# A change to a kernel

A Trainium2 kernel in Tile. Each change is traced through the code before it is run; then its result is given, and at the end why.

## The inputs

From the reference program:

~~~python
kernel_name = 'mk_seq_postln_d2_jaxref_r8_359c28'
~~~

The reference program's inputs, by name, type and shape:

~~~text
L0_attn_x: float32 [4, 512, 256]
L0_attn_Wq: float32 [256, 256]
L0_attn_Wk: float32 [256, 256]
L0_attn_Wv: float32 [256, 256]
L0_attn_Wp: float32 [256, 256]
L0_attn_bp: float32 [256]
L0_ffn_router_w: float32 [256, 8]
L0_ffn_router_b: float32 [8]
L0_ffn_expert_w: float32 [8, 256, 256]
L0_ffn_expert_b: float32 [8, 256]
L0_ffn_out_w: float32 [256, 256]
L0_ffn_out_b: float32 [256]
L1_attn_w_q: float32 [256, 2048]
L1_attn_w_kv: float32 [256, 1024]
L1_attn_w_dense: float32 [2048, 256]
L1_ffn_router_w: float32 [8, 256]
L1_ffn_w1: float32 [1024, 256]
L1_ffn_b1: float32 [1024]
L1_ffn_w2: float32 [256, 1024]
L1_ffn_b2: float32 [256]
~~~

## The kernel

This version passes the check below. Parts that the changes do not touch are left out, as marked.

~~~python
from contextlib import ExitStack
import concourse.bass as bass
import concourse.tile as tile
from concourse import mybir
from concourse._compat import with_exitstack
F32 = mybir.dt.float32
F32R = mybir.dt.float32r
BF16 = mybir.dt.bfloat16
U32 = mybir.dt.uint32
AF = mybir.ActivationFunctionType
ALU = mybir.AluOpType
AX = mybir.AxisListType
PSUM = bass.MemoryType.PSUM
DRAM = bass.MemoryType.DRAM
P = 128
NB = 4
T = 512
E = 256
NT = NB * T
NTILE = NT // P
H0 = 16
D0 = 16
NE = 8
H1 = 16
G1 = 4
FF = 1024
CAP = 64
EPS = 1e-5
NEG = -3.0e38
SC0 = 0.25
SC1 = 128.0 ** -0.5
def split(nc, hi, lo, src):
    nc.scalar.copy(hi, src)
    nc.vector.tensor_tensor(lo, src, hi.bitcast(F32), ALU.subtract)
def split_sb(nc, hi, lo, src):
    nc.vector.tensor_copy(hi, src)
    nc.vector.tensor_tensor(lo, src, hi.bitcast(F32), ALU.subtract)
@with_exitstack
def kernel_body(
    ctx: ExitStack,
    tc: tile.TileContext,
    x, xT, wqkvT, wpT, bp,
    rw0, rb0, ew, eb, ow, ob,
    wq, wkv, wd,
    rw1T, w1T, b1c, w2T, b2,
    ident_d, maskT_d, mask1_d, blk_d, sel_d, tri_d, iota_d,
    out,
):
    nc = tc.nc
    PE, ACT, DVE, POOL, SP = nc.tensor, nc.scalar, nc.vector, nc.gpsimd, nc.sync
    cp = ctx.enter_context(tc.tile_pool(name="cp", bufs=1))
    lnp = ctx.enter_context(tc.tile_pool(name="lnp", bufs=2))
    dr = ctx.enter_context(tc.tile_pool(name="dr", bufs=2, space=DRAM))
    ident = cp.tile([P, P], F32, name="ident")
    SP.dma_start(ident, ident_d)
    identb = cp.tile([P, P], BF16, name="identb")
    DVE.tensor_copy(identb, ident)
    maskT = cp.tile([P, P], BF16, name="maskT")
    mask1 = cp.tile([P, 2, P], BF16, name="mask1")
    blk = cp.tile([64, T], BF16, name="blk")
    sel = cp.tile([64, 2, P], BF16, name="sel")
    tri = cp.tile([P, P], BF16, name="tri")
    onesb = cp.tile([P, P], BF16, name="onesb")
    DVE.memset(onesb, 1.0)
    iota = cp.tile([P, NE], F32, name="iota")
    SP.dma_start(iota, iota_d[None, :].to_broadcast([P, NE]))
    half = cp.tile([P, 4], F32, name="half")
    POOL.memset(half, -0.5)
    with tc.tile_pool(name="cst", bufs=1) as st:
        m0 = st.tile([P, P], F32, name="m0")
        m1 = st.tile([P, P], F32, name="m1")
        bk = st.tile([64, T], F32, name="bk")
        se = st.tile([64, 2, P], F32, name="se")
        tr = st.tile([P, P], F32, name="tr")
        SP.dma_start(m0, maskT_d)
        SP.dma_start(m1, mask1_d)
        SP.dma_start(bk, blk_d)
        SP.dma_start(se, sel_d)
        SP.dma_start(tr, tri_d)
        DVE.tensor_copy(maskT, m0)
        DVE.tensor_copy(mask1[:, 0, :], m1)
        DVE.tensor_copy(mask1[:, 1, :], m1)
        DVE.tensor_copy(blk, bk)
        DVE.tensor_copy(sel, se)
        DVE.tensor_copy(tri, tr)
    X = cp.tile([P, NTILE, E], F32, name="X")
    R = [cp.tile([P, 2, 4, 16], F32, name=f"R{i}") for i in range(2)]
    for r in R:
        DVE.memset(r, NEG)
    def bcast(src, n, pool, name):
        t = pool.tile([P, n], F32, name=name)
        SP.dma_start(t, src[None, :].to_broadcast([P, n]))
        return t
    def layernorm(b, src, dst, tag):
        st = lnp.tile([P, 4, 6], F32, tag="st", name=f"st{tag}{b}")
        mv = lnp.tile([P, 4, 2], F32, tag="mv", name=f"mv{tag}{b}")
        rs = lnp.tile([P, 4], F32, tag="rs", name=f"rs{tag}{b}")
        for t in range(4):
            DVE.bn_stats(st[:, t, :], src[:, t, :])
            DVE.bn_aggr(mv[:, t, :], st[:, t, :])
        POOL.tensor_scalar(rs, mv[:, :, 1], EPS, 0.0, ALU.add, ALU.add)
        POOL.tensor_tensor(rs, rs, half, ALU.pow)
        for t in range(4):
            DVE.tensor_scalar(dst[:, t, :], src[:, t, :], mv[:, t, 0:1], rs[:, t:t + 1],
                              ALU.subtract, ALU.mult)
    def transpose_batch(b, xh, xl, psp, tag):
        for c in range(2):
            ps = psp.tile([P, T], F32, tag=tag, name=f"tp{b}{c}")
            for t in range(4):
                PE.transpose(ps[:, t * P:(t + 1) * P], X[:, 4 * b + t, c * P:(c + 1) * P], ident)
            split(nc, xh[:, c, :], xl[:, c, :], ps)
    def mm3(ps, lh, ll, rh, rl, start, stop):
        PE.matmul(ps, lh, rh, start=start, stop=False)
        PE.matmul(ps, lh, rl, start=False, stop=False)
        PE.matmul(ps, ll, rh, start=False, stop=stop)
    def shift_rows(r, rtp, tag, zp, name):
        r2 = zp.tile([P, 32], F32, tag="r2", name=f"r2{name}")
        DVE.tensor_reduce(r2.rearrange("p (h k) -> p h k", h=2),
                          r.rearrange("p h s k -> p h k s"), AX.X, ALU.max)
        rt = rtp.tile([P, T], F32, tag=tag, name=f"rt{name}")
        PE.transpose(rt[0:32, 0:P], r2, ident)
        mn = zp.tile([32, 32], F32, tag="mn", name=f"mn{name}")
        DVE.tensor_reduce(mn, rt[0:32, 0:P].rearrange("p (q i) -> p i q", i=32), AX.X, ALU.max, negate=True)
        mb = zp.tile([64, 32], BF16, tag="mb", name=f"mb{name}")
        DVE.tensor_copy(mb[0:32, :], mn)
        DVE.tensor_tensor(mb[32:64, :], mn, mb[0:32, :], ALU.subtract)
        z = zp.tile([64, T], BF16, tag="z", name=f"z{name}")
        DVE.tensor_tensor(z.rearrange("p (k i) -> p k i", i=32), blk.rearrange("p (k i) -> p k i", i=32),
                          mb[:, None, :].to_broadcast([64, 16, 32]), ALU.mult)
        return z
    with ExitStack() as s0:
        wp0 = s0.enter_context(tc.tile_pool(name="wp0", bufs=1))
        wqh = wp0.tile([P, 2, 768], F32R, name="wqh")
        wql = wp0.tile([P, 2, 768], F32R, name="wql")
        wph = wp0.tile([P, 2, E], F32R, name="wph")
        wpl = wp0.tile([P, 2, E], F32R, name="wpl")
        with tc.tile_pool(name="wst0", bufs=1) as st:
            a = st.tile([P, 2, 768], F32, name="wa")
            SP.dma_start(a, wqkvT.rearrange("(c p) n -> p c n", p=P))
            split(nc, wqh, wql, a)
            a = st.tile([P, 2, E], F32, name="wb")
            SP.dma_start(a, wpT.rearrange("(c p) n -> p c n", p=P))
            split(nc, wph, wpl, a)
        bpb = bcast(bp, E, wp0, "bpb")
        zz = wp0.tile([2, 2048], F32, name="zz")
        DVE.memset(zz, 0.0)
        QS = [wp0.tile([P, 2048], F32R, name=f"QS{i}") for i in range(3)]
        KS = [wp0.tile([P, 2048], F32R, name=f"KS{i}") for i in range(3)]
        for i in range(3):
            POOL.memset(QS[i].bitcast(F32), 0.0)
            POOL.memset(KS[i].bitcast(F32), 0.0)
            POOL.memset(KS[i][64:66, :].bitcast(F32), 1.0)
        QR = wp0.tile([48, H0, P], F32, name="QR")
        KR = wp0.tile([48, H0, P], F32, name="KR")
        Vt = [wp0.tile([P, 64, 32], F32, name=f"Vt{i}") for i in range(2)]
        for v in Vt:
            DVE.memset(v[:, :, D0:], 1.0)
        ap = s0.enter_context(tc.tile_pool(name="ap0", bufs=1))
        a2 = s0.enter_context(tc.tile_pool(name="ap02", bufs=2))
        pp = s0.enter_context(tc.tile_pool(name="pp0", bufs=7))
        psm = s0.enter_context(tc.tile_pool(name="psm0", bufs=2, space=PSUM))
        pss = s0.enter_context(tc.tile_pool(name="pss0", bufs=3, space=PSUM))
        psw = s0.enter_context(tc.tile_pool(name="psw0", bufs=2, space=PSUM))
        psv = s0.enter_context(tc.tile_pool(name="psv0", bufs=1, space=PSUM))
        scrs = {}
        pts = {}
        rms = {}
        cts = {}
        def stageA(b):
            xt = ap.tile([P, 2, T], F32, tag="xt", name=f"xt{b}")
            SP.dma_start(xt, xT[:, b * T:(b + 1) * T].rearrange("(c p) t -> p c t", p=P))
            SP.dma_start(X[:, 4 * b:4 * b + 4, :],
                         x[b * T:(b + 1) * T, :].rearrange("(t p) e -> p t e", p=P))
            xh = ap.tile([P, 2, T], F32R, tag="xh", name=f"xh{b}")
            xl = ap.tile([P, 2, T], F32R, tag="xl", name=f"xl{b}")
            split(nc, xh, xl, xt)
            yield
            scr = dr.tile([4, 2 * P, T], F32, tag="scr", name=f"scr{b}")
            for wi in range(2):
                for c in range(2):
                    ps = psw.tile([P, T], F32, tag="w", name=f"qk{b}{wi}{c}")
                    col = wi * E + c * P
                    for k in range(2):
                        mm3(ps, wqh[:, k, col:col + P], wql[:, k, col:col + P],
                            xh[:, k, :], xl[:, k, :], k == 0, k == 1)
                    hl = ap.tile([P, 2, T], F32R, tag="hl", name=f"hl{b}{wi}{c}")
                    split(nc, hl[:, 0, :], hl[:, 1, :], ps)
                    SP.dma_start(scr[2 * wi:2 * wi + 2, c * P:(c + 1) * P, :].rearrange("w p t -> p w t"),
                                 hl.bitcast(F32))
                    yield
            scrs[b] = (scr, xh, xl)
        def stageV(b):
            _, xh, xl = scrs[b]
            vs = ap.tile([P, 4, E], F32, tag="vs", name=f"vs{b}")
            for t2 in range(2):
                ps = psw.tile([P, T], F32, tag="w", name=f"v{b}{t2}")
                for tt in range(2):
                    t = 2 * t2 + tt
                    for k in range(2):
                        mm3(ps[:, tt * E:(tt + 1) * E], xh[:, k, t * P:(t + 1) * P], xl[:, k, t * P:(t + 1) * P],
                            wqh[:, k, 2 * E:], wql[:, k, 2 * E:], k == 0, k == 1)
                ACT.copy(vs[:, 2 * t2:2 * t2 + 2, :].rearrange("p t e -> p (t e)"), ps)
                yield
            vd = dr.tile([T, E], F32, tag="vd", name=f"vd{b}")
            SP.dma_start(vd.rearrange("(t p) e -> p t e", p=P), vs)
            SP.dma_start(Vt[b % 2][:, :, 0:D0],
                         vd.rearrange("(k r) (c d) -> (r c) k d", r=8, d=D0))
            for t in range(4):
                POOL.tensor_tensor(X[:, 4 * b + t, :], X[:, 4 * b + t, :], bpb, ALU.add)
            yield
        def load_raw(g):
            scr = scrs[g // 4][0]
            cols = slice(P * (g % 4), P * (g % 4) + P)
            for dst, ks in ((QR, (0, 1, 0)), (KR, (2, 2, 3))):
                for r, k in enumerate(ks):
                    SP.dma_start(dst[16 * r:16 * r + 16, :, :],
                                 scr[k, :, cols].rearrange("(c d) t -> d c t", d=D0))
        def relay(g):
            for dst, src in ((QS[g % 3], QR), (KS[g % 3], KR)):
                POOL.tensor_scalar(dst[0:48, :].rearrange("p (t c) -> p t c", c=16),
                                   src.rearrange("p c t -> p t c"), 1.0, 0.0, ALU.mult, ALU.add)
            SP.dma_start(QS[g % 3][64:66, :].bitcast(F32), zz)
        def maxpass(n):
            g, i = n // 4, n % 4
            q, k = QS[g % 3], KS[g % 3]
            if i == 0:
                rms[g] = a2.tile([P, 4, 4], F32, tag="rm", name=f"rm{g}")
            rm = rms[g]
            qb = lambda j: q[:, T * i + P * j:T * i + P * j + P]
            kb = lambda m: k[:, T * i:T * i + m]
            def red(j, src):
                DVE.tensor_reduce(rm[:, i, j:j + 1], src, AX.X, ALU.max, negate=True)
            a = psm.tile([P, T], F32, tag="m", name=f"ma{n}")
            PE.matmul(a, qb(3), kb(512), start=True, stop=False)
            PE.matmul(a[:, 384:512], identb, maskT, start=False, stop=True)
            red(3, a)
            a = psm.tile([P, T], F32, tag="m", name=f"mb{n}")
            PE.matmul(a[:, 0:384], qb(2), kb(384), start=True, stop=False)
            PE.matmul(a[:, 256:384], identb, maskT, start=False, stop=True)
            red(2, a[:, 0:384])
            a = psm.tile([P, T], F32, tag="m", name=f"mc{n}")
            PE.matmul(a[:, 0:256], qb(1), kb(256), start=True, stop=True, skip_group_check=True)
            PE.matmul(a[:, 256:512], qb(0), kb(256), start=False, stop=True, skip_group_check=True)
            PE.matmul(a[:, 128:256], identb, maskT, start=False, stop=True, skip_group_check=True)
            PE.matmul(a[:, 256:384], identb, maskT, start=False, stop=True, skip_group_check=True)
            red(1, a[:, 0:256])
            red(0, a[:, 256:384])
        def chain(g):
            rt = psw.tile([P, T], F32, tag="w", name=f"rt{g}")
            PE.transpose(rt[0:16, 0:P], rms[g].rearrange("p h k -> p (h k)"), ident)
            hl = a2.tile([16, 2, P], F32R, tag="mhl", name=f"mhl{g}")
            split(nc, hl[:, 0, :], hl[:, 1, :], rt[0:16, 0:P])
            for w in range(2):
                SP.dma_start(QS[g % 3][64 + w:65 + w, :].bitcast(F32).rearrange("o (h t) -> o h t", t=P),
                             hl[:, w, :].bitcast(F32))
        def scores0(n):
            g, i = n // 4, n % 4
            q, k = QS[g % 3], KS[g % 3]
            kk = lambda j: k[:, T * i + P * j:T * i + P * j + P]
            qq = lambda j: q[:, T * i + P * j:T * i + T]
            pt = pp.tile([P, 1280], F32, tag="pt", name=f"pt{n}")
            pts[n] = pt
            A = pss.tile([P, T], F32, tag="s", name=f"A{n}")
            PE.matmul(A, kk(0), qq(0), start=True, stop=False)
            PE.matmul(A[:, 0:P], identb, mask1[:, 0, :], start=False, stop=True)
            ACT.activation(pt[:, 0:512], A, AF.Exp, scale=SC0)
            B = pss.tile([P, T], F32, tag="s", name=f"B{n}")
            PE.matmul(B[:, 0:384], kk(1), qq(1), start=True, stop=False)
            PE.matmul(B[:, 0:P], identb, mask1[:, 0, :], start=False, stop=True)
            ACT.activation(pt[:, 512:896], B[:, 0:384], AF.Exp, scale=SC0)
            C = pss.tile([P, T], F32, tag="s", name=f"C{n}")
            PE.matmul(C[:, 0:256], kk(3), qq(2), start=True, stop=True, skip_group_check=True)
            PE.matmul(C[:, 256:512], kk(2), qq(2), start=False, stop=True, skip_group_check=True)
            PE.matmul(C[:, 128:384], identb, mask1.rearrange("p a q -> p (a q)"), start=False, stop=True,
                      skip_group_check=True)
            ACT.activation(pt[:, 896:1280], C[:, 128:512], AF.Exp, scale=SC0)
        OFF0 = (0, 512, 1024, 896)
        pvs = {}
        def pv0(g, j):
            b, hq = g // 4, g % 4
            if j == 0:
                pvs[g] = psv.tile([P, T], F32, tag="pv", name=f"pv{g}")
            pv = pvs[g]
            n = T - P * j
            for i in range(4):
                PE.matmul(pv[32 * i:32 * i + 32, P * j:T], Vt[b % 2][:, 16 * hq + 4 * i + j, :],
                          pts[4 * g + i][:, OFF0[j]:OFF0[j] + n],
                          start=(j == 0), stop=(j == 3), tile_position=(0, 32 * i))
            if j == 3:
                u = a2.tile([P, T], F32, tag="u", name=f"u{g}")
                ACT.copy(u, pv)
                if hq == 0:
                    cts[b] = (a2.tile([P, 2, T], F32, tag="ct", name=f"ct{b}"),
                              dr.tile([H0, T], F32, tag="sd", name=f"sd{b}"))
                ct, sd = cts[b]
                for i in range(4):
                    r = 16 * ((4 * hq + i) % 8)
                    SP.dma_start(ct[r:r + 16, hq // 2, :], u[32 * i:32 * i + 16, :])
                SP.dma_start(sd[4 * hq:4 * hq + 4, :], u[16::32, :])
        ctx_s = {}
        def stageC(b, c):
            ct, sd = cts[b]
            rc = a2.tile([P, 32], F32, tag="rc", name=f"rc{b}{c}")
            SP.dma_start(rc, sd[8 * c:8 * c + 8, :].rearrange("h (a f) -> (h a) f", f=32))
            yield
            yield
            DVE.reciprocal(rc, rc)
            rd = dr.tile([8, T], F32, tag="rd", name=f"rd{b}{c}")
            SP.dma_start(rd.rearrange("h (a f) -> (h a) f", f=32), rc)
            rb = a2.tile([P, T], F32, tag="rb", name=f"rb{b}{c}")
            SP.dma_start(rb, rd[:, None, :].to_broadcast([8, 16, T]))
            yield
            yield
            yield
            if c == 0:
                ctx_s[b] = (ap.tile([P, 2, T], F32R, tag="nh", name=f"nh{b}"),
                            ap.tile([P, 2, T], F32R, tag="nl", name=f"nl{b}"))
            nh, nl = ctx_s[b]
            POOL.tensor_tensor(ct[:, c, :], ct[:, c, :], rb, ALU.mult)
            split(nc, nh[:, c, :], nl[:, c, :], ct[:, c, :])
            yield
            if c == 0:
                return
            for t2 in range(2):
                ps = psw.tile([P, T], F32, tag="w", name=f"wp{b}{t2}")
                for tt in range(2):
                    t = 2 * t2 + tt
                    for k in range(2):
                        mm3(ps[:, tt * E:(tt + 1) * E], nh[:, k, t * P:(t + 1) * P], nl[:, k, t * P:(t + 1) * P],
                            wph[:, k, :], wpl[:, k, :], k == 0, k == 1)
                xs = X[:, 4 * b + 2 * t2:4 * b + 2 * t2 + 2, :].rearrange("p t e -> p (t e)")
                DVE.tensor_tensor(xs, xs, ps, ALU.add)
                yield
            layernorm(b, X[:, 4 * b:4 * b + 4, :], X[:, 4 * b:4 * b + 4, :], "a")
            yield
        fillA, fillC = [], []
        def step(q):
            while q:
                try:
                    next(q[0])
                    return True
                except StopIteration:
                    q.pop(0)
            return False
        NH = NB * H0
        for st_ in (stageA(0), stageV(0)):
            for _ in st_:
                pass
        for n in range(-12, NH + 4):
            if (n + 8) % 4 == 0 and 0 <= n + 8 < NH:
                relay((n + 8) // 4)
            if (n + 12) % 4 == 0 and n + 12 < NH:
                g = (n + 12) // 4
                if g % 4 == 0 and g > 0:
                    while step(fillA):
                        pass
                load_raw(g)
                if g % 4 == 1 and g // 4 + 1 < NB:
                    fillA.append(stageA(g // 4 + 1))
            if 0 <= n + 6 < NH:
                maxpass(n + 6)
                if (n + 6) % 4 == 3:
                    chain((n + 6) // 4)
            if n >= 4:
                pv0(n // 4 - 1, n % 4)
            if 0 <= n < NH:
                scores0(n)
            if n >= 4 and n % 16 == 4 and n // 16 + 1 < NB:
                fillA.append(stageV(n // 16 + 1))
            step(fillA)
            if n >= 4:
                g = n // 4 - 1
                if n % 4 == 3 and g % 2 == 1:
                    fillC.append(stageC(g // 4, (g % 4) // 2))
            step(fillC)
        while step(fillC):
            pass
    def top2(L, pool, tag):
        mx = pool.tile([P, 4, 8], F32, tag="mx", name=f"mx{tag}")
        ix = pool.tile([P, 4, 8], U32, tag="ix", name=f"ix{tag}")
        for t in range(4):
            DVE.max(mx[:, t, :], L[:, t, :])
            DVE.max_index(ix[:, t, :], mx[:, t, :], L[:, t, :])
        ixf = pool.tile([P, 4, 2], F32, tag="ixf", name=f"ixf{tag}")
        DVE.tensor_copy(ixf, ix[:, :, 0:2])
        oh = pool.tile([P, 2, 4, NE], F32, tag="oh", name=f"oh{tag}")
        for k in range(2):
            DVE.tensor_tensor(oh[:, k], iota[:, None, :].to_broadcast([P, 4, NE]),
                              ixf[:, :, k:k + 1].to_broadcast([P, 4, NE]), ALU.is_equal)
        return mx, oh
    def router(b, xh, xl, rh, rl, psp, tag):
        ps = psp.tile([P, T], F32, tag=tag, name=f"ro{b}")
        for t in range(4):
            for k in range(2):
                mm3(ps[:, t * NE:(t + 1) * NE], xh[:, k, t * P:(t + 1) * P], xl[:, k, t * P:(t + 1) * P],
                    rh[:, k, :], rl[:, k, :], k == 0, k == 1)
        return ps[:, 0:4 * NE].rearrange("p (t e) -> p t e", e=NE)
    with ExitStack() as s1:
        wp1 = s1.enter_context(tc.tile_pool(name="wp1", bufs=1))
        ewh = wp1.tile([P, 2, NE, E], F32R, name="ewh")
        ewl = wp1.tile([P, 2, NE, E], F32R, name="ewl")
        owh = wp1.tile([P, 2, E], F32R, name="owh")
        owl = wp1.tile([P, 2, E], F32R, name="owl")
        rwh = wp1.tile([P, 2, NE], F32R, name="rwh")
        rwl = wp1.tile([P, 2, NE], F32R, name="rwl")
        ebr = wp1.tile([65, NE * E], BF16, name="ebr")
        with tc.tile_pool(name="wst1", bufs=2) as st:
            for c in range(2):
                a = st.tile([P, NE, E], F32, tag="ea", name=f"ea{c}")
                SP.dma_start(a, ew[:, c * P:(c + 1) * P, :].rearrange("e p o -> p e o"))
                split_sb(nc, ewh[:, c], ewl[:, c], a)
            a = st.tile([P, 2, E], F32, tag="oa", name="oa")
            SP.dma_start(a, ow.rearrange("(c p) n -> p c n", p=P))
            split_sb(nc, owh, owl, a)
            a = st.tile([P, 2, NE], F32, tag="ra", name="ra")
            SP.dma_start(a, rw0.rearrange("(c p) n -> p c n", p=P))
            split_sb(nc, rwh, rwl, a)
            a = st.tile([65, NE * E], F32, tag="eb", name="eba", bufs=1)
# ... lines 419 to 430 left out
        w2 = s1.enter_context(tc.tile_pool(name="wk1", bufs=2))
        psb = s1.enter_context(tc.tile_pool(name="ps1", bufs=4, space=PSUM))
        for b in range(NB):
            xh = w2.tile([P, 2, T], F32R, tag="xh", name=f"fxh{b}")
            xl = w2.tile([P, 2, T], F32R, tag="xl", name=f"fxl{b}")
            transpose_batch(b, xh, xl, psb, "t")
            L = w2.tile([P, 4, NE], F32, tag="L", name=f"L{b}")
# ... lines 438 to 440 left out
            g = w2.tile([P, 2, 4], F32, tag="g", name=f"g{b}")
# ... lines 442 to 448 left out
            gate = w2.tile([P, 4, NE], F32, tag="gate", name=f"gate{b}")
            DVE.tensor_tensor(gate, oh[:, 0], oh[:, 1], ALU.add)
            comb = w2.tile([P, 4, E], F32, tag="comb", name=f"comb{b}")
            for t in range(4):
                POOL.tensor_tensor(X[:, 4 * b + t, :], X[:, 4 * b + t, :], obb, ALU.add)
                for e2 in range(NE // 2):
                    ps = psb.tile([P, T], F32, tag="e", name=f"ex{b}{t}{e2}")
# ... lines 456 to 460 left out
                    ge = w2.tile([P, 2, E], F32, tag="ge", name=f"ge{b}{t}{e2}", bufs=3)
# ... lines 462 to 469 left out
            ch = w2.tile([P, 2, T], F32R, tag="ch", name=f"ch{b}")
            cl = w2.tile([P, 2, T], F32R, tag="cl", name=f"cl{b}")
            for c in range(2):
                ps = psb.tile([P, T], F32, tag="t", name=f"ct{b}{c}")
# ... lines 474 to 476 left out
            for t2 in range(2):
                ps = psb.tile([P, T], F32, tag="e", name=f"oo{b}{t2}")
# ... lines 479 to 486 left out
    with ExitStack() as s2:
        wp2 = s2.enter_context(tc.tile_pool(name="wp2", bufs=1))
        wqh = wp2.tile([P, 2, H1 * P], F32R, name="wq1h")
        wql = wp2.tile([P, 2, H1 * P], F32R, name="wq1l")
        wkh = wp2.tile([P, 2, 2 * G1 * P], F32R, name="wkh")
        wkl = wp2.tile([P, 2, 2 * G1 * P], F32R, name="wkl")
        wdh = wp2.tile([P, H1, E], F32R, name="wdh")
        wdl = wp2.tile([P, H1, E], F32R, name="wdl")
        with tc.tile_pool(name="wst2", bufs=2) as st:
            for c in range(2):
                a = st.tile([P, 2048], F32, tag="a", name=f"qa{c}")
                SP.dma_start(a, wq[c * P:(c + 1) * P, :])
                split_sb(nc, wqh[:, c], wql[:, c], a)
            a = st.tile([P, 2048], F32, tag="a", name="kva")
# ... lines 501 to 503 left out
            for c in range(2):
                a = st.tile([P, 2048], F32, tag="a", name=f"da{c}")
# ... lines 506 to 508 left out
        ones32 = wp2.tile([P, 32], F32, name="ones32")
        DVE.memset(ones32, 1.0)
        w1 = s2.enter_context(tc.tile_pool(name="w12", bufs=1))
        w2 = s2.enter_context(tc.tile_pool(name="w22", bufs=2))
        zp = s2.enter_context(tc.tile_pool(name="zp2", bufs=2))
        psc = s2.enter_context(tc.tile_pool(name="psc2", bufs=1, space=PSUM))
        psw = s2.enter_context(tc.tile_pool(name="psw2", bufs=3, space=PSUM))
        st = {}
        def proj_batch(b):
            xh = w1.tile([P, 2, T], F32R, tag="xh", name=f"axh{b}")
            xl = w1.tile([P, 2, T], F32R, tag="xl", name=f"axl{b}")
            transpose_batch(b, xh, xl, psw, "w")
            st["x", b] = (xh, xl)
        def proj_v(b, g2):
            xh, xl = st["x", b]
            v = w2.tile([P, 4, 2 * P], F32, tag="v", name=f"v1{b}{g2}")
            c0 = 512 + 2 * P * g2
            for t2 in range(2):
                ps = psw.tile([P, T], F32, tag="w", name=f"vp{b}{g2}{t2}")
# ... lines 528 to 534 left out
        def proj_k(b, g):
            xh, xl = st["x", b]
            kh = w2.tile([P, T], F32R, tag="kh", name=f"kh{b}{g}")
            kl = w2.tile([P, T], F32R, tag="kl", name=f"kl{b}{g}")
            ps = psw.tile([P, T], F32, tag="w", name=f"kp{b}{g}")
            for k in range(2):
                mm3(ps, wkh[:, k, g * P:(g + 1) * P], wkl[:, k, g * P:(g + 1) * P],
                    xh[:, k, :], xl[:, k, :], k == 0, k == 1)
            split(nc, kh, kl, ps)
            st["k", b, g] = (kh, kl)
        def proj_q(p):
# ... lines 546 to 553 left out
            qh = w2.tile([P, 2, T], F32R, tag="qh", name=f"qh{p}")
            ql = w2.tile([P, 2, T], F32R, tag="ql", name=f"ql{p}")
            for i in range(2):
                h = 4 * g + 2 * hp + i
                ps = psw.tile([P, T], F32, tag="w", name=f"qp{p}{i}")
# ... lines 559 to 563 left out
        def scores1(p, r):
# ... lines 565 to 567 left out
            bk = [psc.tile([P, T], F32, tag=f"S{i}", name=f"S{p}{i}") for i in range(5)]
            def s3(o, j, q, start, stop):
                kj = slice(P * j, P * (j + 1))
                PE.matmul(o, kh[:, kj], q(qh), start=start, stop=True, skip_group_check=True)
                PE.matmul(o, kh[:, kj], q(ql), start=False, stop=True, skip_group_check=True)
                PE.matmul(o, kl[:, kj], q(qh), start=False, stop=True, skip_group_check=True)
            def tm(o, i_, n_, last=True):
                PE.matmul(o, identb, mask1 if n_ == 2 else mask1[:, 0, :], start=False, stop=True,
                          skip_group_check=True)
            def red(o, i_):
                DVE.tensor_reduce(o, i_, AX.X, ALU.max, apply_transpose=True)
# ... lines 579 to 594 left out
        def exp1(p, bk, z):
            pt = w2.tile([P, 5, T], F32, tag="pt", name=f"p1{p}", bufs=3)
            def sh(o, i, c0, c1):
                PE.matmul(o, sel[:, i, :], z[:, c0:c1], start=False, stop=True, skip_group_check=True)
# ... lines 599 to 609 left out
            return pt
        def chunks(pt, i):
            return [
                (0, 0, 512, pt[:, i, :]),
                (1, 256, 512, pt[:, 2, 256 * i:256 * i + 256]),
                (1, 128, 256, pt[:, 3, P * i:P * i + P]),
                (3, 384, 512, pt[:, 3, 256 + P * i:256 + P * i + P]),
                (2, 256, 512, pt[:, 4, 256 * i:256 * i + 256]),
            ]
        def pv1(p, i):
            b, g = p // 8, (p // 2) % 4
            pt = st["p", p]
            v = st["v", b, g // 2]
            ps = psw.tile([P, T], F32, tag="w", name=f"pv{p}{i}")
            cs = chunks(pt, i)
            for n, (j, c0, c1, src) in enumerate(cs):
                PE.matmul(ps[:, c0:c1], v[:, j, (g % 2) * P:(g % 2 + 1) * P], src, start=(n == 0), stop=(n == 4))
            if (p % 2, i) == (0, 0):
                st["u", p // 2] = w2.tile([P, 4, T], F32, tag="u", name=f"u{p}")
            ACT.copy(st["u", p // 2][:, 2 * (p % 2) + i, :], ps)
        def sums1(gi):
            ps = psw.tile([P, T], F32, tag="w", name=f"sm{gi}")
# ... lines 632 to 637 left out
            sb = w1.tile([P, T], F32, tag="sb", name=f"sb{gi}")
            ACT.copy(sb, ps)
            sd = dr.tile([4, T], F32, tag="sd1", name=f"sd1{gi}")
            SP.dma_start(sd, sb[0::32, :])
            rc = zp.tile([P, 16], F32, tag="rc", name=f"rc1{gi}")
            SP.dma_start(rc, sd.rearrange("h (a f) -> (h a) f", f=16))
            st["rc", gi] = rc
        def recip1(gi):
            rc = st["rc", gi]
            DVE.reciprocal(rc, rc)
            rd = dr.tile([4, T], F32, tag="rd1", name=f"rd1{gi}")
            SP.dma_start(rd.rearrange("h (a f) -> (h a) f", f=16), rc)
            rb = w1.tile([P, 4, T], F32R, tag="rb", name=f"rb1{gi}")
            SP.dma_start(rb.bitcast(F32).rearrange("p h t -> p (h t)"),
                         rd.rearrange("h t -> (h t)")[None, :].to_broadcast([P, 4 * T]))
            st["rb", gi] = rb
        def dense1(gi, part):
            b, g = gi // 4, gi % 4
            if part == 0:
                u, rb = st["u", gi], st["rb", gi]
                nh = w1.tile([P, 4, T], F32R, tag="nh", name=f"nh1{gi}")
# ... lines 659 to 666 left out
            ps = psw.tile([P, T], F32, tag="w", name=f"dn{gi}{t2}")
# ... lines 668 to 676 left out
        NP = 32
# ... lines 678 to 701 left out
    with ExitStack() as s3:
        wp3 = s3.enter_context(tc.tile_pool(name="wp3", bufs=1))
        w1h = wp3.tile([P, 2, FF], F32R, name="w1h")
        w1l = wp3.tile([P, 2, FF], F32R, name="w1l")
        w2h = wp3.tile([P, 8, E], F32R, name="w2h")
        w2l = wp3.tile([P, 8, E], F32R, name="w2l")
        rwh = wp3.tile([P, 2, NE], F32R, name="rw1h")
        rwl = wp3.tile([P, 2, NE], F32R, name="rw1l")
        with tc.tile_pool(name="wst3", bufs=1) as st3:
            a = st3.tile([P, 2, FF], F32, name="w1a")
            SP.dma_start(a, w1T.rearrange("(c p) n -> p c n", p=P))
            split_sb(nc, w1h, w1l, a)
            a = st3.tile([P, 8, E], F32, name="w2a")
            SP.dma_start(a, w2T.rearrange("(c p) n -> p c n", p=P))
            split_sb(nc, w2h, w2l, a)
            a = st3.tile([P, 2, NE], F32, name="rwa")
            SP.dma_start(a, rw1T.rearrange("(c p) n -> p c n", p=P))
            split_sb(nc, rwh, rwl, a)
        b1s = wp3.tile([P, 8], F32, name="b1s")
        SP.dma_start(b1s, b1c)
        b2b = bcast(b2, E, wp3, "b2b")
        wk = s3.enter_context(tc.tile_pool(name="wk3", bufs=2))
        wk1 = s3.enter_context(tc.tile_pool(name="wk31", bufs=1))
        psb = s3.enter_context(tc.tile_pool(name="ps3", bufs=4, space=PSUM))
        xs = []
        oha = wk1.tile([P, 2, NTILE, NE], F32, name="oha")
        ohb = wk1.tile([P, 2, NTILE, NE], BF16, name="ohb")
        pr = wk1.tile([P, 2, NTILE], F32, name="pr")
        for b in range(NB):
            xh = wk1.tile([P, 2, T], F32R, tag=f"xh{b}", name=f"gxh{b}")
            xl = wk1.tile([P, 2, T], F32R, tag=f"xl{b}", name=f"gxl{b}")
            transpose_batch(b, xh, xl, psb, "t")
            xs.append((xh, xl))
            L = wk.tile([P, 4, NE], F32, tag="L", name=f"L1{b}")
# ... lines 736 to 741 left out
            s = wk.tile([P, 4], F32, tag="s", name=f"s{b}")
# ... lines 743 to 747 left out
        NG = 2 * NTILE
        ohbf = ohb.rearrange("p k t e -> p (k t e)")
        pw = psb.tile([P, T], F32, tag="t", name="pw")
        PE.matmul(pw[:, 0:NG * NE], tri, ohbf, start=True, stop=True)
        pt_ = psb.tile([P, T], F32, tag="t", name="ptot")
        PE.matmul(pt_[:, 0:NG * NE], onesb, ohbf, start=True, stop=True)
        pa = [wk1.tile([P, NG, NE], F32, name=f"pfx{i}") for i in range(2)]
# ... lines 755 to 768 left out
        kp = wk1.tile([P, 2, NTILE], F32, name="kp")
        DVE.tensor_reduce(kp.rearrange("p k t -> p (k t)"), pos, AX.X, ALU.add)
        DVE.tensor_tensor(kp, kp, pr, ALU.mult)
        wt = wk1.tile([P, NTILE], F32, name="wt")
        DVE.tensor_tensor(wt, kp[:, 0, :], kp[:, 1, :], ALU.add)
        for b in range(NB):
            xh, xl = xs[b]
            gh = wk1.tile([P, 8, T], F32R, tag="gh", name=f"gh{b}")
            gl = wk1.tile([P, 8, T], F32R, tag="gl", name=f"gl{b}")
            for f in range(8):
                ps = psb.tile([P, T], F32, tag="e", name=f"h1{b}{f}")
# ... lines 780 to 782 left out
                ge = wk.tile([P, T], F32, tag="ge", name=f"ge1{b}{f}")
                ACT.activation(ge, ps, AF.Gelu, bias=b1s[:, f:f + 1])
                split_sb(nc, gh[:, f, :], gl[:, f, :], ge)
            for t2 in range(2):
                ps = psb.tile([P, T], F32, tag="e", name=f"o1{b}{t2}")
# ... lines 788 to 792 left out
                y = wk.tile([P, 2, E], F32, tag="y", name=f"y{b}{t2}")
# ... lines 794 to 799 left out
            o = wk.tile([P, 4, E], F32, tag="o", name=f"o{b}")
            layernorm(b, X[:, 4 * b:4 * b + 4, :], o, "d")
            SP.dma_start(out[b * T:(b + 1) * T, :].rearrange("(t p) e -> p t e", p=P), o)
_OUTS = [((2048, 256), 'float32')]
# ... lines 804 to 807 left out
    kk = np.arange(128)
    q = np.arange(128)
    neg = np.float32(-1.0e37)
    mask1 = np.where(kk[:, None] > q[None, :], neg, np.float32(0))
# ... lines 812 to 829 left out
def kernel(**inputs):
# ... lines 831 to 837 left out
    for n, a in enumerate(_layout(inputs)):
        a = _np.ascontiguousarray(a)
        arrays[f"in_{n}_dram"] = a
        args.append(nc.dram_tensor(f"in_{n}_dram", a.shape, _mybir.dt.from_np(a.dtype), kind="ExternalInput").ap())
    for i, (shape, dtype) in enumerate(_OUTS):
        dt = _mybir.dt.from_np(_np.dtype(dtype))
        args.append(nc.dram_tensor(f"out_{i}_dram", shape, dt, kind="ExternalOutput").ap())
# ... lines 845 to 849 left out
~~~

## The check

Each version is built for the chip and then run in the instruction-level simulator with its race detector on. The run must end, and the outputs must be finite and agree with the reference within bounds. A version can fail by a data race, a semaphore race, a deadlock, NaN or inf, wrong values, a read of memory that it has not written, or a refusal by the build. The simulator fills memory that was never written with NaN and refuses most reads of bytes that still belong to an earlier tile. Tile gives a tile its slot at its first write; tiles of one tag take their slots in the order in which the code first writes them, while other ready work may be reordered; a deadlock over slots is found when the kernel is built.

## Change 1, to the kernel above

~~~diff
--- before.py
+++ after.py
@@ -52,32 +52,31 @@
     lnp = ctx.enter_context(tc.tile_pool(name="lnp", bufs=2))
     dr = ctx.enter_context(tc.tile_pool(name="dr", bufs=2, space=DRAM))
     ident = cp.tile([P, P], F32, name="ident")
-    SP.dma_start(ident, ident_d)
     identb = cp.tile([P, P], BF16, name="identb")
-    DVE.tensor_copy(identb, ident)
-    maskT = cp.tile([P, P], BF16, name="maskT")
+    maskT = cp.tile([P, T], BF16, name="maskT")
     mask1 = cp.tile([P, 2, P], BF16, name="mask1")
     blk = cp.tile([64, T], BF16, name="blk")
     sel = cp.tile([64, 2, P], BF16, name="sel")
     tri = cp.tile([P, P], BF16, name="tri")
     onesb = cp.tile([P, P], BF16, name="onesb")
-    DVE.memset(onesb, 1.0)
     iota = cp.tile([P, NE], F32, name="iota")
-    SP.dma_start(iota, iota_d[None, :].to_broadcast([P, NE]))
     half = cp.tile([P, 4], F32, name="half")
-    POOL.memset(half, -0.5)
-    with tc.tile_pool(name="cst", bufs=1) as st:
-        m0 = st.tile([P, P], F32, name="m0")
-        m1 = st.tile([P, P], F32, name="m1")
-        bk = st.tile([64, T], F32, name="bk")
-        se = st.tile([64, 2, P], F32, name="se")
-        tr = st.tile([P, P], F32, name="tr")
+    def consts(st):
+        SP.dma_start(ident, ident_d)
+        POOL.memset(half, -0.5)
+        DVE.memset(onesb, 1.0)
+        DVE.memset(maskT, 0.0)
+        m0, m1, tr = st[:, 0:128], st[:, 128:256], st[:, 256:384]
+        bk = st[0:64, 384:896]
+        se = st[0:64, 896:1152].rearrange("p (a q) -> p a q", a=2)
         SP.dma_start(m0, maskT_d)
         SP.dma_start(m1, mask1_d)
         SP.dma_start(bk, blk_d)
         SP.dma_start(se, sel_d)
         SP.dma_start(tr, tri_d)
-        DVE.tensor_copy(maskT, m0)
+        SP.dma_start(iota, iota_d[None, :].to_broadcast([P, NE]))
+        POOL.tensor_copy(identb, ident)
+        DVE.tensor_copy(maskT[:, 384:512], m0)
         DVE.tensor_copy(mask1[:, 0, :], m1)
         DVE.tensor_copy(mask1[:, 1, :], m1)
         DVE.tensor_copy(blk, bk)
@@ -130,52 +129,43 @@
         return z
     with ExitStack() as s0:
         wp0 = s0.enter_context(tc.tile_pool(name="wp0", bufs=1))
-        wqh = wp0.tile([P, 2, 768], F32R, name="wqh")
-        wql = wp0.tile([P, 2, 768], F32R, name="wql")
         wph = wp0.tile([P, 2, E], F32R, name="wph")
         wpl = wp0.tile([P, 2, E], F32R, name="wpl")
-        with tc.tile_pool(name="wst0", bufs=1) as st:
-            a = st.tile([P, 2, 768], F32, name="wa")
-            SP.dma_start(a, wqkvT.rearrange("(c p) n -> p c n", p=P))
-            split(nc, wqh, wql, a)
-            a = st.tile([P, 2, E], F32, name="wb")
-            SP.dma_start(a, wpT.rearrange("(c p) n -> p c n", p=P))
-            split(nc, wph, wpl, a)
-        bpb = bcast(bp, E, wp0, "bpb")
-        zz = wp0.tile([2, 2048], F32, name="zz")
+        zz = wp0.tile([2, P], F32, name="zz")
         DVE.memset(zz, 0.0)
-        QS = [wp0.tile([P, 2048], F32R, name=f"QS{i}") for i in range(3)]
-        KS = [wp0.tile([P, 2048], F32R, name=f"KS{i}") for i in range(3)]
-        for i in range(3):
-            POOL.memset(QS[i].bitcast(F32), 0.0)
-            POOL.memset(KS[i].bitcast(F32), 0.0)
-            POOL.memset(KS[i][64:66, :].bitcast(F32), 1.0)
+        NBUF = 4
+        QS = [wp0.tile([P, 2048], F32R, name=f"QS{i}") for i in range(NBUF)]
+        KS = [wp0.tile([P, 2048], F32R, name=f"KS{i}") for i in range(NBUF)]
         QR = wp0.tile([48, H0, P], F32, name="QR")
         KR = wp0.tile([48, H0, P], F32, name="KR")
         Vt = [wp0.tile([P, 64, 32], F32, name=f"Vt{i}") for i in range(2)]
-        for v in Vt:
-            DVE.memset(v[:, :, D0:], 1.0)
-        ap = s0.enter_context(tc.tile_pool(name="ap0", bufs=1))
+        junk = wp0.tile([P, T], BF16, name="junk")
         a2 = s0.enter_context(tc.tile_pool(name="ap02", bufs=2))
         pp = s0.enter_context(tc.tile_pool(name="pp0", bufs=7))
         psm = s0.enter_context(tc.tile_pool(name="psm0", bufs=2, space=PSUM))
         pss = s0.enter_context(tc.tile_pool(name="pss0", bufs=3, space=PSUM))
         psw = s0.enter_context(tc.tile_pool(name="psw0", bufs=2, space=PSUM))
         psv = s0.enter_context(tc.tile_pool(name="psv0", bufs=1, space=PSUM))
+        sa = ExitStack()
+        ap = sa.enter_context(tc.tile_pool(name="apA", bufs=1))
+        wqh = ap.tile([P, 2, 768], F32R, name="wqh")
+        wql = ap.tile([P, 2, 768], F32R, name="wql")
         scrs = {}
+        vds = {}
         pts = {}
         rms = {}
         cts = {}
+        def load_x(b):
+            xt = ap.tile([P, 2, T], F32, tag="xt", name=f"xt{b}", bufs=2)
+            SP.dma_start(xt, xT[:, b * T:(b + 1) * T].rearrange("(c p) t -> p c t", p=P))
+            return xt
         def stageA(b):
-            xt = ap.tile([P, 2, T], F32, tag="xt", name=f"xt{b}")
-            SP.dma_start(xt, xT[:, b * T:(b + 1) * T].rearrange("(c p) t -> p c t", p=P))
-            SP.dma_start(X[:, 4 * b:4 * b + 4, :],
-                         x[b * T:(b + 1) * T, :].rearrange("(t p) e -> p t e", p=P))
+            xt = load_x(b) if b else xt0
             xh = ap.tile([P, 2, T], F32R, tag="xh", name=f"xh{b}")
             xl = ap.tile([P, 2, T], F32R, tag="xl", name=f"xl{b}")
             split(nc, xh, xl, xt)
             yield
-            scr = dr.tile([4, 2 * P, T], F32, tag="scr", name=f"scr{b}")
+            scr = dr.tile([4, 2 * P, T], F32, tag="scr", name=f"scr{b}", bufs=4)
             for wi in range(2):
                 for c in range(2):
                     ps = psw.tile([P, T], F32, tag="w", name=f"qk{b}{wi}{c}")
@@ -188,9 +178,7 @@
                     SP.dma_start(scr[2 * wi:2 * wi + 2, c * P:(c + 1) * P, :].rearrange("w p t -> p w t"),
                                  hl.bitcast(F32))
                     yield
-            scrs[b] = (scr, xh, xl)
-        def stageV(b):
-            _, xh, xl = scrs[b]
+            scrs[b] = scr
             vs = ap.tile([P, 4, E], F32, tag="vs", name=f"vs{b}")
             for t2 in range(2):
                 ps = psw.tile([P, T], F32, tag="w", name=f"v{b}{t2}")
@@ -201,79 +189,78 @@
                             wqh[:, k, 2 * E:], wql[:, k, 2 * E:], k == 0, k == 1)
                 ACT.copy(vs[:, 2 * t2:2 * t2 + 2, :].rearrange("p t e -> p (t e)"), ps)
                 yield
-            vd = dr.tile([T, E], F32, tag="vd", name=f"vd{b}")
-            SP.dma_start(vd.rearrange("(t p) e -> p t e", p=P), vs)
+            vds[b] = dr.tile([T, E], F32, tag="vd", name=f"vd{b}", bufs=4)
+            SP.dma_start(vds[b].rearrange("(t p) e -> p t e", p=P), vs)
+            yield
+        def load_v(b):
             SP.dma_start(Vt[b % 2][:, :, 0:D0],
-                         vd.rearrange("(k r) (c d) -> (r c) k d", r=8, d=D0))
-            for t in range(4):
-                POOL.tensor_tensor(X[:, 4 * b + t, :], X[:, 4 * b + t, :], bpb, ALU.add)
-            yield
+                         vds[b].rearrange("(k r) (c d) -> (r c) k d", r=8, d=D0))
         def load_raw(g):
-            scr = scrs[g // 4][0]
+            scr = scrs[g // 4]
             cols = slice(P * (g % 4), P * (g % 4) + P)
             for dst, ks in ((QR, (0, 1, 0)), (KR, (2, 2, 3))):
                 for r, k in enumerate(ks):
                     SP.dma_start(dst[16 * r:16 * r + 16, :, :],
                                  scr[k, :, cols].rearrange("(c d) t -> d c t", d=D0))
         def relay(g):
-            for dst, src in ((QS[g % 3], QR), (KS[g % 3], KR)):
-                POOL.tensor_scalar(dst[0:48, :].rearrange("p (t c) -> p t c", c=16),
-                                   src.rearrange("p c t -> p t c"), 1.0, 0.0, ALU.mult, ALU.add)
-            SP.dma_start(QS[g % 3][64:66, :].bitcast(F32), zz)
+            q, k = QS[g % NBUF], KS[g % NBUF]
+            ACT.copy(k[0:48, :].rearrange("p (t c) -> p t c", c=16), KR.rearrange("p c t -> p t c"))
+            POOL.tensor_scalar(q[0:48, :].rearrange("p (t c) -> p c t", c=16), QR, 1.0, 0.0, ALU.mult, ALU.add)
+            SP.dma_start(q[64:66, :].bitcast(F32).rearrange("p (a b) -> p a b", b=P),
+                         zz[:, None, :].to_broadcast([2, 16, P]))
         def maxpass(n):
             g, i = n // 4, n % 4
-            q, k = QS[g % 3], KS[g % 3]
+            q, k = QS[g % NBUF], KS[g % NBUF]
             if i == 0:
                 rms[g] = a2.tile([P, 4, 4], F32, tag="rm", name=f"rm{g}")
             rm = rms[g]
             qb = lambda j: q[:, T * i + P * j:T * i + P * j + P]
             kb = lambda m: k[:, T * i:T * i + m]
             def red(j, src):
-                DVE.tensor_reduce(rm[:, i, j:j + 1], src, AX.X, ALU.max, negate=True)
+                m = P * (j + 1)
+                DVE.tensor_tensor_reduce(junk[:, 0:m], src, maskT[:, T - m:T], 1.0, NEG, ALU.add, ALU.max,
+                                         rm[:, i, j:j + 1])
             a = psm.tile([P, T], F32, tag="m", name=f"ma{n}")
-            PE.matmul(a, qb(3), kb(512), start=True, stop=False)
-            PE.matmul(a[:, 384:512], identb, maskT, start=False, stop=True)
+            PE.matmul(a, qb(3), kb(512), start=True, stop=True)
             red(3, a)
             a = psm.tile([P, T], F32, tag="m", name=f"mb{n}")
-            PE.matmul(a[:, 0:384], qb(2), kb(384), start=True, stop=False)
-            PE.matmul(a[:, 256:384], identb, maskT, start=False, stop=True)
+            PE.matmul(a[:, 0:384], qb(2), kb(384), start=True, stop=True)
             red(2, a[:, 0:384])
             a = psm.tile([P, T], F32, tag="m", name=f"mc{n}")
-            PE.matmul(a[:, 0:256], qb(1), kb(256), start=True, stop=True, skip_group_check=True)
-            PE.matmul(a[:, 256:512], qb(0), kb(256), start=False, stop=True, skip_group_check=True)
-            PE.matmul(a[:, 128:256], identb, maskT, start=False, stop=True, skip_group_check=True)
-            PE.matmul(a[:, 256:384], identb, maskT, start=False, stop=True, skip_group_check=True)
+            PE.matmul(a[:, 0:256], qb(1), kb(256), start=True, stop=True)
+            PE.matmul(a[:, 256:512], qb(0), kb(256), start=True, stop=True)
             red(1, a[:, 0:256])
             red(0, a[:, 256:384])
         def chain(g):
             rt = psw.tile([P, T], F32, tag="w", name=f"rt{g}")
             PE.transpose(rt[0:16, 0:P], rms[g].rearrange("p h k -> p (h k)"), ident)
             hl = a2.tile([16, 2, P], F32R, tag="mhl", name=f"mhl{g}")
-            split(nc, hl[:, 0, :], hl[:, 1, :], rt[0:16, 0:P])
+            DVE.tensor_scalar(hl[:, 0, :], rt[0:16, 0:P], -1.0, None, ALU.mult)
+            DVE.scalar_tensor_tensor(hl[:, 1, :], rt[0:16, 0:P], -1.0, hl[:, 0, :].bitcast(F32),
+                                     ALU.mult, ALU.subtract)
             for w in range(2):
-                SP.dma_start(QS[g % 3][64 + w:65 + w, :].bitcast(F32).rearrange("o (h t) -> o h t", t=P),
+                SP.dma_start(QS[g % NBUF][64 + w:65 + w, :].bitcast(F32).rearrange("o (h t) -> o h t", t=P),
                              hl[:, w, :].bitcast(F32))
         def scores0(n):
             g, i = n // 4, n % 4
-            q, k = QS[g % 3], KS[g % 3]
+            q, k = QS[g % NBUF], KS[g % NBUF]
             kk = lambda j: k[:, T * i + P * j:T * i + P * j + P]
             qq = lambda j: q[:, T * i + P * j:T * i + T]
             pt = pp.tile([P, 1280], F32, tag="pt", name=f"pt{n}")
             pts[n] = pt
             A = pss.tile([P, T], F32, tag="s", name=f"A{n}")
-            PE.matmul(A, kk(0), qq(0), start=True, stop=False)
-            PE.matmul(A[:, 0:P], identb, mask1[:, 0, :], start=False, stop=True)
+            PE.matmul(A, kk(0), qq(0), start=True, stop=True)
             ACT.activation(pt[:, 0:512], A, AF.Exp, scale=SC0)
             B = pss.tile([P, T], F32, tag="s", name=f"B{n}")
-            PE.matmul(B[:, 0:384], kk(1), qq(1), start=True, stop=False)
-            PE.matmul(B[:, 0:P], identb, mask1[:, 0, :], start=False, stop=True)
+            PE.matmul(B[:, 0:384], kk(1), qq(1), start=True, stop=True)
             ACT.activation(pt[:, 512:896], B[:, 0:384], AF.Exp, scale=SC0)
             C = pss.tile([P, T], F32, tag="s", name=f"C{n}")
-            PE.matmul(C[:, 0:256], kk(3), qq(2), start=True, stop=True, skip_group_check=True)
-            PE.matmul(C[:, 256:512], kk(2), qq(2), start=False, stop=True, skip_group_check=True)
-            PE.matmul(C[:, 128:384], identb, mask1.rearrange("p a q -> p (a q)"), start=False, stop=True,
-                      skip_group_check=True)
+            PE.matmul(C[:, 0:256], kk(3), qq(2), start=True, stop=True)
+            PE.matmul(C[:, 256:512], kk(2), qq(2), start=True, stop=True)
             ACT.activation(pt[:, 896:1280], C[:, 128:512], AF.Exp, scale=SC0)
+            for sl in (pt.rearrange("p (a q) -> p a q", q=P)[:, 0:5:4, :],
+                       pt.rearrange("p (a q) -> p a q", q=P)[:, 7:9, :]):
+                POOL.affine_select(sl, sl, [[0, 2], [1, P]], ALU.is_ge, 0.0, 0, -1)
         OFF0 = (0, 512, 1024, 896)
         pvs = {}
         def pv0(g, j):
@@ -290,7 +277,7 @@
                 u = a2.tile([P, T], F32, tag="u", name=f"u{g}")
                 ACT.copy(u, pv)
                 if hq == 0:
-                    cts[b] = (a2.tile([P, 2, T], F32, tag="ct", name=f"ct{b}"),
+                    cts[b] = (ap.tile([P, 2, T], F32, tag="ct", name=f"ct{b}", bufs=2),
                               dr.tile([H0, T], F32, tag="sd", name=f"sd{b}"))
                 ct, sd = cts[b]
                 for i in range(4):
@@ -307,7 +294,7 @@
             DVE.reciprocal(rc, rc)
             rd = dr.tile([8, T], F32, tag="rd", name=f"rd{b}{c}")
             SP.dma_start(rd.rearrange("h (a f) -> (h a) f", f=32), rc)
-            rb = a2.tile([P, T], F32, tag="rb", name=f"rb{b}{c}")
+            rb = ap.tile([P, T], F32, tag="rb", name=f"rb{b}{c}", bufs=2)
             SP.dma_start(rb, rd[:, None, :].to_broadcast([8, 16, T]))
             yield
             yield
@@ -343,20 +330,39 @@
                     q.pop(0)
             return False
         NH = NB * H0
-        for st_ in (stageA(0), stageV(0)):
-            for _ in st_:
-                pass
-        for n in range(-12, NH + 4):
-            if (n + 8) % 4 == 0 and 0 <= n + 8 < NH:
-                relay((n + 8) // 4)
-            if (n + 12) % 4 == 0 and n + 12 < NH:
-                g = (n + 12) // 4
-                if g % 4 == 0 and g > 0:
-                    while step(fillA):
-                        pass
-                load_raw(g)
-                if g % 4 == 1 and g // 4 + 1 < NB:
-                    fillA.append(stageA(g // 4 + 1))
+        xt0 = load_x(0)
+        for c in range(2):
+            a = pp.tile([P, 1280], F32, tag="pt", name=f"wa{c}")
+            SP.dma_start(a[:, 0:768], wqkvT[c * P:(c + 1) * P, :])
+            split(nc, wqh[:, c], wql[:, c], a[:, 0:768])
+        a = pp.tile([P, 1280], F32, tag="pt", name="wb")
+        SP.dma_start(a[:, 0:512].rearrange("p (c n) -> p c n", c=2), wpT.rearrange("(c p) n -> p c n", p=P))
+        wbv = a[:, 0:512].rearrange("p (c n) -> p c n", c=2)
+        split(nc, wph, wpl, wbv)
+        consts(pp.tile([P, 1280], F32, tag="pt", name="cst"))
+        bpb = bcast(bp, E, wp0, "bpb")
+        for i in range(NBUF):
+            POOL.memset(QS[i].bitcast(F32), 0.0)
+            POOL.memset(KS[i].bitcast(F32), 0.0)
+            POOL.memset(KS[i][64:66, :].bitcast(F32), 1.0)
+        for v in Vt:
+            DVE.memset(v[:, :, D0:], 1.0)
+        for _ in stageA(0):
+            pass
+        fillA = [stageA(1), stageA(2), stageA(3)]
+        for n in range(-14, NH + 4):
+            if (n + 10) % 4 == 0 and 0 <= n + 10 < NH:
+                relay((n + 10) // 4)
+            if (n + 14) % 4 == 0 and n + 14 < NH:
+                load_raw((n + 14) // 4)
+            if n % 16 == 12 or n == -10:
+                b = max(0, n // 16 + 1)
+                if b < NB:
+                    load_v(b)
+                    SP.dma_start(X[:, 4 * b:4 * b + 4, :],
+                                 x[b * T:(b + 1) * T, :].rearrange("(t p) e -> p t e", p=P))
+                    for t in range(4):
+                        POOL.tensor_tensor(X[:, 4 * b + t, :], X[:, 4 * b + t, :], bpb, ALU.add)
             if 0 <= n + 6 < NH:
                 maxpass(n + 6)
                 if (n + 6) % 4 == 3:
@@ -365,9 +371,14 @@
                 pv0(n // 4 - 1, n % 4)
             if 0 <= n < NH:
                 scores0(n)
-            if n >= 4 and n % 16 == 4 and n // 16 + 1 < NB:
-                fillA.append(stageV(n // 16 + 1))
-            step(fillA)
+            if n < 4:
+                for _ in range(2):
+                    step(fillA)
+            if n == 3:
+                while step(fillA):
+                    pass
+                sa.close()
+                ap = s0.enter_context(tc.tile_pool(name="apC", bufs=1))
             if n >= 4:
                 g = n // 4 - 1
                 if n % 4 == 3 and g % 2 == 1:
~~~

### Trace

1. Hunks in order.
 - Constants: `maskT` in `cp` goes from `[P, P]` to `[P, T]` BF16. Staging pool `cst` becomes `consts(st)`, on views of one [P,1280] tile. `identb` is copied on POOL.
 - Layer-0 setup: pool `wst0` is removed, `zz` shrinks, `QS`/`KS` become 4 deep, and `junk` is added. Pool `apA` opens last and holds `wqh`, `wql`.
 - `stageA` absorbs `stageV`. `scr` and `vd` get bufs=4, and `load_v` is new.
 - `relay` splits over ACT and POOL. `maxpass` uses `tensor_tensor_reduce`, and `chain` negates.
 - `scores0` masks after Exp with `affine_select`.
 - `ct`, `rb` move to `ap`. The schedule starts at -14, and `apA` closes at n=3 before `apC` opens.

2. Constants. The views are m0 0:128, m1 128:256, tr 256:384, bk 384:896 and se 896:1152, all disjoint and inside 1280. `DVE.memset(maskT, 0.0)` precedes `DVE.tensor_copy(maskT[:, 384:512], m0)`, so all 512 columns are written. `ident`, `iota`, `half`, `onesb` are written in `consts`, called before the first use in `chain`.

3. Is the mask aligned for each `red`? With m = 512, 384, 256, 128, the slice `maskT[:, T - m:T]` ends in the triangle. The diagonal blocks are a[384:512], a[256:384], a[128:256] and, for j=0, a[256:384]. Each matches. One input is in PSUM and one in SBUF, so the one-PSUM-input limit holds. `junk` is bf16 in SBUF, and the maximum goes to fp32 `rm`.

4. Sign. `rm` now holds +max. `chain` writes hi = -rt, then lo = -rt - hi, so QS rows 64 and 65 still carry the negative maximum against the ones in KS.

5. Do two `start=True` matmuls in one bank damage data? In `mc` the second clears the bits of the whole 2 KiB bank. The Trainium skill's PSUM page says that only bits are cleared, not data, and no later matmul accumulates into either half. Columns 0:256 survive. Tile C is the same.

6. Post-Exp mask. pt blocks of 128: A's diagonal is block 0 and B's is block 4, given by `0:5:4`. C[:,128:256] (k3,q3) is block 7 and C[:,256:384] (k2,q2) is block 8, given by `7:9`. The condition q - k >= 0 keeps exactly what `mask1` kept, and the fill is 0. Before the fill, masked scores go through Exp unmasked; overflow would need a difference above about 350, and the select replaces the value instead of multiplying it. POOL touches only SBUF here.

7. `relay` layouts. K: output `p t c` from KR `p t c`. Q: output `p c t` from QR `p c t`. Both are [48,16,128] up to order. The `zz` broadcast gives [2,16,128] for rows 64:66. The source may repeat; the destination elements are each named once.

8. Loop. `relay(g)` runs at n=4g-10 and `load_raw(g)` at 4g-14. At n=-10, `relay(0)` precedes `load_raw(1)`, so QR is read before it is overwritten. `relay(4)` at n=6 reuses QS[0], last read by `scores0(3)` at n=3. `maxpass(4g)` runs at 4g-6, `chain(g)` at 4g-3, `scores0(4g)` at 4g. A middle trip, g=8: 22, 26, 29, 32. The last, g=15: relay at 50, scores0 60..63.

9. Filling. Each `stageA` yields 8 times, so three need 24 steps; n=-14..3 gives 36, and n=3 drains the rest. `load_raw(4)` at n=2 finds `scrs[1]`, set by about n=-12. Four `scr` and `vd` buffers serve four batches.

10. Is b=0 loaded twice? n=-10 gives b=0, and n=-4 has n%16=12 and n//16+1=0, so yes. The second trip reloads X before adding `bpb`, so the bias is present once. n=12, 28, 44 give 1, 2, 3, and n=60 gives 4 and is skipped. `load_v(2)` at 28 follows the last `pv0` of batch 0 at n=19.

11. Pool switch. `ap` is a closure variable, rebound at n=3. The first `ct` is made at n=7, so `ct`, `rb`, `nh`, `nl` come from `apC`. `apA` was the last pool opened, so closing it keeps stack order. The `pt` tag starts with wa0, wa1, wb and cst, all finished with before the ring of 7 wraps.

12. Layer-0 SBUF bytes per partition: cp 21824 (ident 512, identb 256, maskT 1024, mask1 512, blk 1024, sel 512, tri 256, onesb 256, iota 32, half 32, X 16384, R 1024); lnp 320; wp0 104960; a2 6528; pp 35840; apA 36864 (weights 12288, xt 8192, xh and xl 8192, hl 4096, vs 4096). The sum is 206336. The Trainium skill's SBUF page leaves 224 - 16 = 208 KiB, or 212992. It fits. `apC` (20480) is smaller.

13. `cp` lives through every phase, and `maskT` adds 768 bytes there. Does layer 1's attention still fit? wp2: wqh and wql 32768, wkh and wkl 16384, wdh and wdl 32768, ones32 128, giving 82048. w1: xh and xl 8192, sb 2048, rb 8192, nh 8192, giving 26624. w2: v 4096, kh and kl 4096, qh and ql 8192, u 8192, times 2 = 49152, plus pt 3 x 10240 = 30720. zp: r2 128, mn 128, mb 64, z 1024, rc 64, times 2 = 2816.

14. Before the change: 21056 + 320 + 82048 + 26624 + 49152 + 30720 + 2816 = 212736, which is 256 below 212992. After it: 213504, which is 512 above. The left-out part of `dense1` may hold a low half of `nh`; a separate 8192-byte one would already break the passing version at this limit, and `rb`, declared F32R and the same shape, could be that half. Hidden tiles can only add. Nothing in the diff shrinks a buffer alive in `s2`: the layer-0 pools are closed by then.

15. Weighing. Layer 0's logic, masks, rings and double load close. The riskiest access there is the in-place `affine_select` on `pt`, closed by the block numbering of step 6. What stands is the widened `maskT` in the permanent pool, which takes the `s2` phase from 256 bytes spare to 512 bytes over. The overrun would be met at allocation, before any simulation. Uncertainty rests on the exact limit, which the page gives as about 208 KiB. The forecast is a build refusal for lack of SBUF space.

Verdict before the run: the build refuses it (chance of passing: 27 in 100).

### Result

The version was refused by the build.

~~~text
ValueError: Not enough space for pool "zp2" with 2.75 kb per partition, max_allocated=0 in MemoryType.SB. There was 2.09375 kb per partition left
  Pool allocated at kernel.py:524
  line 857, in kernel: kernel_body(tc, *args)
~~~

## Trying a fix

Steps 13 and 14 found this fault. Pool `zp2` asks 2.75 KiB with 2.09375 left: 672 bytes short, within the 768 that `maskT` added to `cp`. Moving all 1024 bytes of `maskT` to `wp0` ends its life with layer 0, whose `maxpass` is its only printed reader.

~~~diff
--- before.py
+++ after.py
@@ -54,5 +54,4 @@
     ident = cp.tile([P, P], F32, name="ident")
     identb = cp.tile([P, P], BF16, name="identb")
-    maskT = cp.tile([P, T], BF16, name="maskT")
     mask1 = cp.tile([P, 2, P], BF16, name="mask1")
     blk = cp.tile([64, T], BF16, name="blk")
@@ -132,4 +131,5 @@
         wph = wp0.tile([P, 2, E], F32R, name="wph")
         wpl = wp0.tile([P, 2, E], F32R, name="wpl")
+        maskT = wp0.tile([P, T], BF16, name="maskT")
         zz = wp0.tile([2, P], F32, name="zz")
         DVE.memset(zz, 0.0)
~~~

`zp2` should find 2144 + 1024 = 3168 bytes for its 2816, which leaves 352. Layer 0 keeps its total, since the tile only changes pool. `consts` and `maxpass` look `maskT` up when called, after it is bound. A hidden reader in a later layer is unlikely, as the wider shape would already have disturbed it. The remaining risk is a race or wrong value in layer 0 that the refusal hid. Chance of passing: 82 in 100.

The patched version produced NaN or inf.

~~~text
NonfiniteError: dt.float32@A1_658_set:[[512, 128], [1, 512]]_acted has 1 nonfinite elements, 0.00152587890625%
~~~

### A second try, on top of the first

The first fault is gone: the run passes the allocation of `zp2` and shows a fault that the refusal hid. The message gives 1 nonfinite element in an activation of a [128, 512] tile named A1, which is `A` in `scores0(1)`. The change dropped the `mask1` matmuls, so the `AF.Exp` sees future keys, while rows 64 and 65 of QS subtract a maximum over causal keys alone. With SC0 = 0.25, a future score about 355 above that maximum exceeds fp32 range; `affine_select` comes later. Step 6 took this for harmless. A repair must bound the input of Exp in the diagonal blocks of `A`, `B` and `C`. A minimum with 300 does so and keeps the mask on POOL; restoring the matmuls would undo that move.

~~~diff
--- before.py
+++ after.py
@@ -251,11 +251,14 @@
             A = pss.tile([P, T], F32, tag="s", name=f"A{n}")
             PE.matmul(A, kk(0), qq(0), start=True, stop=True)
+            DVE.tensor_scalar(A[:, 0:P], A[:, 0:P], 300.0, None, ALU.min)
             ACT.activation(pt[:, 0:512], A, AF.Exp, scale=SC0)
             B = pss.tile([P, T], F32, tag="s", name=f"B{n}")
             PE.matmul(B[:, 0:384], kk(1), qq(1), start=True, stop=True)
+            DVE.tensor_scalar(B[:, 0:P], B[:, 0:P], 300.0, None, ALU.min)
             ACT.activation(pt[:, 512:896], B[:, 0:384], AF.Exp, scale=SC0)
             C = pss.tile([P, T], F32, tag="s", name=f"C{n}")
             PE.matmul(C[:, 0:256], kk(3), qq(2), start=True, stop=True)
             PE.matmul(C[:, 256:512], kk(2), qq(2), start=True, stop=True)
+            DVE.tensor_scalar(C[:, 128:384], C[:, 128:384], 300.0, None, ALU.min)
             ACT.activation(pt[:, 896:1280], C[:, 128:512], AF.Exp, scale=SC0)
             for sl in (pt.rearrange("p (a q) -> p a q", q=P)[:, 0:5:4, :],
~~~

In the diagonal blocks Exp now sees at most 75, so its result stays finite, and the select sets the masked ones to 0. Kept scores lie at or near 0 or below after the shift, so the bound leaves them alone; blocks off the diagonal hold only causal keys. The new instruction has one PSUM input and an fp32 PSUM output, and no matmul accumulates afterwards. A later fault in the select or pool switch could remain. Chance of passing: 84 in 100.

The patched version passed the check.

The run confirms both patches together: the pools fit, and no activation is reported nonfinite; the patched version was not run on a chip. The minimum cures the overflow, as Exp sees at most 75. By the printed code `affine_select` already put 0 in place of a masked result before `pv0` read it, so the minimum removes the nonfinite value that the check refused; no wrong output was shown. Its cost is three DVE instructions in each `scores0`, between matmul and Exp. The try's "blocks off the diagonal hold only causal keys" holds for the blocks that Exp reads: columns 0:128 of `C` hold future keys, but Exp does not read them. The message does not name the element; that it lay in a diagonal block follows from the pass, since the minimum changes only those blocks.

## Why change 1 failed

The first rule is that a pool must fit in what the open pools leave; it comes from the message, and lifetimes and sizes come from the code. `cp` is entered on the kernel-wide `ctx`. Before the change the `[P, P]` form of `maskT` left `zp2` 96 bytes to spare.

The second rule is that a value discarded after Exp must still be finite when Exp writes it, since the check refuses a nonfinite activation output at that instruction. It comes from the second message. Before the change, `mask1` added -1.0e37 to the masked scores before Exp, which therefore gave 0 there. A maximum over causal keys bounds causal scores alone.

On a chip. The build refuses this version, so no program exists and nothing reaches a chip.

The trace in hindsight. The forecast of a build refusal was right, by the true cause of that refusal. Steps 13 and 14 decided it.

Step 6 has the block numbering right and the size of the difference about right, but took the overflow as harmless because the select replaces the value. The check stops at the Exp output, before the select. Step 15 therefore closed layer 0 too early: the refusal hid a second fault there.

Step 14: "256 below" and "512 above" should be 96 and 672, and so should the same figures in step 15. Its printed sum left 2304 bytes before `zp2`, the message 2144; the 160 missing bytes are not explained by printed lines.

Step 2: "before the first use in `chain`" overlooks `POOL.tensor_copy(identb, ident)`, inside `consts`.

Steps 13 and 14 rested on left-out lines; `rb` reuse was a guess. The result settles that no further 8192-byte tile exists in the open pools and that the limit is exceeded.

To carry over. When a tile in a pool that stays open for the whole kernel grows, add up the bytes of every phase, not only of the phase that uses the tile, and check whether the tile's readers all lie in one phase. When a mask moves behind Exp, see that Exp stays finite on the scores that it now sees unmasked, and bound them where it might not.
